# A change to a kernel

A Trainium2 kernel in Tile for eight cores. Each change is traced through the code before it is run; then its result is given, and at the end why.

## The inputs

From the reference program:

~~~python
kernel_name = 'mk_sandwich_d1_jaxref_r4_25b3a3'
~~~

The reference program's inputs, by name, type and shape, before any split over the cores:

~~~text
L0_attn_x: bfloat16 [16, 512, 256]
L0_attn_proj_local: bfloat16 [256, 256]
L0_attn_proj_global: bfloat16 [256, 256]
L0_attn_Wl_in: bfloat16 [768, 256]
L0_attn_bl_in: bfloat16 [768]
L0_attn_Wl_out: bfloat16 [256, 256]
L0_attn_bl_out: bfloat16 [256]
L0_attn_Wg_in: bfloat16 [768, 256]
L0_attn_bg_in: bfloat16 [768]
L0_attn_Wg_out: bfloat16 [256, 256]
L0_attn_bg_out: bfloat16 [256]
L0_attn_fusion_w: bfloat16 [2]
L0_attn_ln_gamma: bfloat16 [256]
L0_attn_ln_beta: bfloat16 [256]
L0_ffn_w_router: bfloat16 [256, 32]
L0_ffn_w_gate: bfloat16 [32, 256, 256]
L0_ffn_w_up: bfloat16 [32, 256, 256]
L0_ffn_w_down: bfloat16 [32, 256, 256]
~~~

## The kernel

This version passes the check below. Parts that the changes do not touch are left out, as marked.

~~~python
import numpy as np
import ml_dtypes
import concourse.bass as bass
from concourse import mybir
from concourse.libnrt import PhysicalAddress, get_dma_mask_from_physical, logical_to_physical_core_id
F32 = mybir.dt.float32
BF = mybir.dt.bfloat16
I32 = mybir.dt.int32
U32 = mybir.dt.uint32
ACT = mybir.ActivationFunctionType
OP = mybir.AluOpType
AX = mybir.AxisListType
# ... lines 13 to 18 stand in the diff
        "L0_ffn_w_gate": (ax, None, None),
        "L0_ffn_w_up": (ax, None, None),
        "L0_ffn_w_down": (ax, None, None),
    }
def kernel(tc, ins, outs):
    nc = tc.nc
    bf = ml_dtypes.bfloat16
    pid = nc.partition_id()
    out = outs[0]
    rr, qq = np.meshgrid(np.arange(128), np.arange(128), indexing="ij")
    cb = np.zeros((128, 1024), np.float32)
    cb[:, 0:128] = np.eye(128)
    cb[:, 128:256] = rr <= qq
    cb[:, 256:384] = rr > qq
    cb[:, 384:512] = rr > qq
    cb[:, 512:640] = np.where(rr > qq, np.e, 1.0)
    cb[:, 640:768] = (rr // 16) == (qq // 16)
# ... lines 36 to 41 stand in the diff
    cf[:, 2] = np.arange(128)
    cf[:, 3] = 1e-5
    cf[:, 8:40] = np.arange(32)[None]
    cf[:, 40:50] = np.arange(10)[None]
    cf[:, 52:56] = 5000.0 - 1.0 + CAP * np.arange(4)[None]
    cf[:, 64:128] = np.arange(64)[None]
    cf[:, 128:160] = -0.5
    cf_d = nc.inline_tensor(cf, name="c_f32")
    pc = np.zeros((8, 128, 32), np.float32)
    for r in range(8):
        pc[r, :, 0:4] = 4 * r + np.arange(4)[None]
# ... lines 53 to 61 stand in the diff
        tc.tile_pool(name="big", bufs=1) as bp,
        tc.tile_pool(name="pt", bufs=6) as ptp,
        tc.tile_pool(name="psS", bufs=2, space=bass.MemoryType.PSUM) as psS,
        tc.tile_pool(name="psO", bufs=2, space=bass.MemoryType.PSUM) as psO,
        tc.tile_pool(name="psM", bufs=1, space=bass.MemoryType.PSUM) as psM,
        tc.tile_pool(name="psQ", bufs=1, space=bass.MemoryType.PSUM) as psQ,
    ):
        def misc():
            return psM.tile([128, 512], F32, name="misc")
        def miscq():
            return psQ.tile([128, 512], F32, name="miscq")
        def miscb(shape):
            return psM.tile(shape, BF, name="misc")
        xs = cp.tile([128, 8, 256], BF, name="xs")
        xv = ins["L0_attn_x"].rearrange("b s d -> (b s) d").rearrange("(w r t p) d -> r p w t d", w=4, r=8, t=2, p=128)
        def load_x(w):
            nc.sync.dma_start(out=xs[:, 2 * w:2 * w + 2, :], in_=xv[bass.ds(pid, 1), :, w].rearrange("a p t d -> (a p) t d"))
        nc.scalar.preload_act_table_set("natural_log_exp_and_others")
        cbt = cp.tile([128, 1024], BF, name="cbt")
        nc.scalar.dma_start(out=cbt[:], in_=cb_d[:, :])
        ident = cbt[:, 0:128]
        incl = cbt[:, 128:256]
        names = ("local", "global")
        proj = [cp.tile([128, 2, 256], BF, name=f"proj{t}") for t in range(2)]
        win = [cp.tile([128, 6, 256], BF, name=f"win{t}") for t in range(2)]
# ... lines 87 to 99 left out
        cft = cp.tile([128, 256], F32, name="cft")
        nc.gpsimd.dma_start(out=cft[:], in_=cf_d[:, :])
        fw = cp.tile([128, 2], BF, name="fw")
        nc.gpsimd.dma_start(out=fw[:], in_=ins["L0_attn_fusion_w"].rearrange("(o d) -> o d", o=1).to_broadcast([128, 2]))
# ... lines 104 to 111 left out
        nc.gpsimd.dma_start(out=gam[:], in_=ins["L0_attn_ln_gamma"].rearrange("(o d) -> o d", o=1).to_broadcast([128, 256]))
        bet = cp.tile([128, 256], BF, name="bet")
        nc.gpsimd.dma_start(out=bet[:], in_=ins["L0_attn_ln_beta"].rearrange("(o d) -> o d", o=1).to_broadcast([128, 256]))
        wr = cp.tile([128, 2, 32], BF, name="wr")
        nc.sync.dma_start(out=wr[:], in_=ins["L0_ffn_w_router"].rearrange("(i p) e -> p i e", p=128))
        pct = cp.tile([128, 32], F32, name="pct")
        nc.sync.dma_start(out=pct[:], in_=pc_d[bass.ds(pid, 1)].rearrange("a p c -> (a p) c"))
# ... lines 119 to 124 stand in the diff
        nc.vector.memset(onesf[:], 1.0)
        land_t = cp.tile([128, 16640], BF, name="land")
        land = land_t[:, 0:16384]
        V = [land_t[:, 12288 + t * 2176:12288 + (t + 1) * 2176].rearrange("p (t h d) -> p t h d", t=8, h=16) for t in range(2)]
# ... lines 129 to 132 left out
        zw = cp.tile([128, 512], BF, name="zw")
        nc.vector.memset(zw[:], 0.0)
        for _ in range(10):
            ps = psS.tile([128, 2, 512], F32, name="S")
# ... lines 137 to 142 stand in the diff
        bcol = [cp.tile([128, 6], F32, name=f"bcol{t}") for t in range(2)]
# ... lines 144 to 156 stand in the diff
                    transp(ps[:, j, n, :], win[ty][:, n, j * 128:(j + 1) * 128])
                if j == 0:
                    nc.vector.tensor_copy(out=wT[:, j, :].rearrange("p (n d) -> p n d", n=6), in_=ps[:, j, 0:6, :])
                else:
                    nc.scalar.copy(out=wT[:, j, :].rearrange("p (n d) -> p n d", n=6), in_=ps[:, j, 0:6, :])
            pb = misc()
            for n in range(6):
                nc.tensor.matmul(pb[:, n:n + 1], lhsT=binr[ty][:, n * 128:(n + 1) * 128], rhs=ones[0:1, 0:1], start=True, stop=True, skip_group_check=True)
            nc.vector.tensor_scalar(out=bcol[ty][:, 0:2], in0=pb[:, 0:2], scalar1=0.25, scalar2=None, op0=OP.mult)
            nc.vector.tensor_copy(out=bcol[ty][:, 2:6], in_=pb[:, 2:6])
            for i in range(2):
                S = psS.tile([128, 2, 512], F32, name="S")
                for j in range(2):
                    nc.tensor.matmul(S[:, 0, 0:256], lhsT=pT[:, j, i * 128:(i + 1) * 128], rhs=wT[:, j, 0:256], start=(j == 0), stop=(j == 1))
                nc.scalar.mul(wf[ty][:, i, 0:256], S[:, 0, 0:256], 0.25)
                for j in range(2):
                    nc.tensor.matmul(S[:, 1, :], lhsT=pT[:, j, i * 128:(i + 1) * 128], rhs=wT[:, j, 256:768], start=(j == 0), stop=(j == 1))
# ... lines 174 to 191 left out
        def bound_flag():
# ... lines 193 to 205 left out
            po = misc()
# ... lines 207 to 211 left out
        def out_weights():
# ... lines 213 to 216 left out
            fe = wp.tile([128, 2], F32, name="fe")
# ... lines 218 to 248 left out
        def rsqrt_of(var_ap, n, nm, eps=1e-5):
# ... lines 250 to 254 left out
        def stats2(srcs, nm):
            m = wp.tile([128, len(srcs), 2], F32, name="mv" + nm)
            for k, s in enumerate(srcs):
                st = wp.tile([128, 6], F32, name="st")
                nc.vector.bn_stats(out=st[:], in_=s)
                nc.vector.bn_aggr(out=m[:, k, :], in_=st[:])
            return m, rsqrt_of(m[:, :, 1], len(srcs), nm)
# ... lines 262 to 272 left out
            ps = psQ.tile([128, 2, 2, 128], BF, name="miscq")
# ... lines 274 to 279 left out
        def qkv(w, ty, xT):
            ws = slice(w * 256, (w + 1) * 256)
# ... lines 282 to 317 left out
        def local_unit(t, a):
            ts_ = slice(t * 128, (t + 1) * 128)
            S = psS.tile([128, 2, 512], F32, name="S")
            for c in range(2):
                for jj in range(2):
                    j = 2 * a + jj
                    pr = slice(32 * j, 32 * j + 32)
# ... lines 325 to 335 left out
        def global_unit(g, c, a, kt):
            qs = slice(g * 256, (g + 1) * 256)
            ks = slice(g * 256 + kt * 128, g * 256 + (kt + 1) * 128)
            S = psS.tile([128, 2, 512], F32, name="S")
            for jj in range(2):
                j = 2 * a + jj
                pr = slice(32 * j, 32 * j + 32)
                nc.tensor.matmul(S[:, jj, :], lhsT=KT[1][pr, c, ks], rhs=QE[1][pr, c, :, qs], start=True, stop=True, skip_group_check=True)
            P = expo(S)
            Pv = P[:].rearrange("p j (e h q) -> p (j e) h q", e=2, h=2)[:, :, kt, :]
            nc.gpsimd.tensor_tensor(out=Pv, in0=Pv, in1=cbt[:, 512:640].unsqueeze(1).to_broadcast([128, 4, 128]), op=OP.mult)
            return P
        def global_pv(g, c, a, Ps, po):
            for hf in range(2):
                for jj in range(2):
                    for e in range(2):
                        h = 8 * c + 2 * (2 * a + jj) + e
# ... lines 353 to 370 stand in the diff
            nc.vector.memset(mrow[:, 1, 0:128], 0.0)
            nc.vector.tensor_copy(out=mrow[:, 0, 0:128], in_=cbt[:, 896:1024])
            nc.vector.tensor_copy(out=mrow[:, 1, 128:256], in_=cbt[:, 896:1024])
            nc.vector.memset(ON[:, 0:2], 0.0)
            for w in range(4):
                xT = xln(w)
                ONs = scratch(ye, 2048, (2, 2, 256))
                for ty in range(2):
                    ps = miscq()
                    for c in range(2):
                        for i in range(2):
                            nc.tensor.matmul(ps[:, c * 256:(c + 1) * 256], lhsT=wf[ty][:, i, c * 128:(c + 1) * 128], rhs=xT[:, i, :], start=(i == 0), stop=(i == 1), skip_group_check=True)
                    qs_ = scratch(G, 512, (2, 256))
                    nc.vector.tensor_tensor(out=qs_, in0=ps[:].rearrange("p (c d) -> p c d", c=2), in1=bcol[ty][:, 0:2].unsqueeze(2).to_broadcast([128, 2, 256]), op=OP.add)
                    qe = scratch(ye, 0, (2, 2, 256))
# ... lines 386 to 399 left out
                    for qt in range(2):
                        kts = [qt] if ty == 0 else [0, 1]
                        k0, n = kts[0] * 128, 128 * len(kts)
                        for c in range(2):
                            for a in range(2):
                                S = psS.tile([128, 2, 512], F32, name="S")
# ... lines 406 to 409 left out
                                for e in range(2):
                                    for jj in range(2):
                                        j = 2 * a + jj
                                        pr = slice(32 * j, 32 * j + 32)
# ... lines 414 to 420 left out
                                pp = miscb([128, 4, 2, 128])
# ... lines 422 to 446 left out
        x1a = cp.tile([128, 8, 256], F32, name="x1a")
        ha = cp.tile([128, 8, 256], BF, name="ha")
        gate = cp.tile([128, 8], F32, name="gate")
        shift = cp.tile([128, 8], F32, name="shift")
        idf = cp.tile([128, 8], F32, name="idf")
        idsf = cp.tile([128, 4, 16], BF, name="idsf")
        every_t, idb_t, last = {}, {}, {}
        def post(w):
            t0 = 2 * w
            def pm(shape, dt):
                return (psM if w < 3 else psS).tile(shape, dt, name="misc" if w < 3 else "S")
            ps = pm([128, 2, 4, 128], BF)
            for k in range(2):
                for ty in range(2):
                    for c in range(2):
                        transp(ps[:, k, ty * 2 + c, :], ON[:, t0 + k, ty, c * 128:(c + 1) * 128])
            OT = bp.tile([128, 2, 4, 128], BF, name="OT")
            nc.vector.tensor_copy(out=OT[:], in_=ps[:])
            f = pm([128, 512], F32)
            for k in range(2):
                fk = f[:, k * 256:(k + 1) * 256]
                for ty in range(2):
                    for c in range(2):
# ... lines 470 to 476 stand in the diff
            for k in range(2):
                nc.vector.scalar_tensor_tensor(out=z3[:, k, :], in0=z2[:, k, :], scalar=r[:, k:k + 1], in1=bet[:], op0=OP.mult, op1=OP.add)
            m, r = stats2([z3[:, k, :] for k in range(2)], "lnB")
            nc.vector.scalar_tensor_tensor(out=shift[:, t0:t0 + 2], in0=m[:, :, 0], scalar=-1.0, in1=r[:], op0=OP.mult, op1=OP.mult)
            for k in range(2):
                nc.vector.scalar_tensor_tensor(out=x1a[:, t0 + k, :], in0=z3[:, k, :], scalar=r[:, k:k + 1], in1=xs[:, t0 + k, :], op0=OP.mult, op1=OP.add)
            m, r = stats2([x1a[:, t0 + k, :] for k in range(2)], "lnC")
            for k in range(2):
                nc.vector.tensor_scalar(out=ha[:, t0 + k, :], in0=x1a[:, t0 + k, :], scalar1=m[:, k, 0:1], scalar2=r[:, k:k + 1], op0=OP.subtract, op1=OP.mult)
            nc.sync.dma_start(out=rows_d[w][:, :].rearrange("(t p) d -> p t d", p=128), in_=ha[:, t0:t0 + 2, :])
            ps = pm([128, 2, 2, 128], BF)
            for k in range(2):
                for c in range(2):
                    transp(ps[:, k, c, :], ha[:, t0 + k, c * 128:(c + 1) * 128])
# ... lines 491 to 493 left out
            for k in range(2):
                for c in range(2):
                    nc.tensor.matmul(lg[:, k * 32:k * 32 + 32], lhsT=hT[:, k, c, :], rhs=wr[:, c, :], start=(c == 0), stop=(c == 1), skip_group_check=True)
# ... lines 497 to 506 left out
            transp(pi[:], idb[:])
            mine = wp.tile([2, 128], BF, name="mine")
            nc.vector.tensor_copy(out=mine[:], in_=pi[:])
            every = cp.tile([2, 8, 128], BF, name=f"every{w}")
# ... lines 511 to 517 stand in the diff
                inc2 = cc.remote_dma_broadcast_einops(dst, src, remote_sem=rv2, repeat="R c -> S (R c)")
                cc.wait_inc(rv, inc, acquire=[every[:]])
                cc.wait_inc(rv2, inc2, acquire=[dst])
            nm = wp.tile([128, 2], F32, name="nm")
            nc.vector.tensor_scalar(out=nm[:], in0=mx[:, :, 0], scalar1=-1.0, scalar2=None, op0=OP.mult)
            ex = bp.tile([128, 2, 32], F32, name="ex")
            se = wp.tile([128, 2], F32, name="se")
            for k in range(2):
                last["act"] = nc.scalar.activation(out=ex[:, k, :], in_=ls[:, k, :], func=ACT.Exp, bias=nm[:, k:k + 1], accum_out=se[:, k:k + 1])
# ... lines 527 to 557 stand in the diff
            nc.vector.tensor_tensor(out=s4[:], in0=ppv, in1=cft[:, 52:56].unsqueeze(1).to_broadcast([128, 16, 4]), op=OP.add)
            nc.vector.tensor_tensor(out=s4[:], in0=s4[:], in1=v[:], op=OP.mult)
            zs = wp.tile([128, 16], F32, name="zs")
            nc.vector.reduce_sum(out=zs[:], in_=s4[:], axis=AX.X)
            si = wp.tile([128, 16], I32, name="si")
            nc.vector.tensor_scalar(out=si[:], in0=zs[:], scalar1=-5000.0, scalar2=None, op0=OP.add)
            hi = wp.tile([128, 16], I32, name="hi")
            nc.vector.tensor_scalar(out=hi[:], in0=si[:], scalar1=7, scalar2=None, op0=OP.arith_shift_right)
            lo = wp.tile([128, 16], I32, name="lo")
            nc.vector.tensor_scalar(out=lo[:], in0=si[:], scalar1=127, scalar2=None, op0=OP.bitwise_and)
            lof = wp.tile([128, 16], BF, name="lof")
# ... lines 569 to 610 stand in the diff
            nc.vector.tensor_tensor(out=pr[:], in0=ppv, in1=oho[:], op=OP.mult)
            po = wp.tile([128, 2], F32, name="posv")
            nc.vector.reduce_sum(out=po[:], in_=pr[:], axis=AX.X)
            ii = wp.tile([128, 2], I32, name="ii")
            nc.vector.tensor_copy(out=ii[:], in_=io)
            i3 = wp.tile([128, 2], I32, name="i3")
# ... lines 617 to 630 stand in the diff
        qkv(0, 0, xT)
        fold(1)
        qkv(0, 1, xT)
        for w in range(1, 4):
            xstat(w)
        yg = cp.tile([128, 8, 256], BF, name="yg")
        for w in range(4):
# ... lines 638 to 643 left out
            def flush():
                u, P = pend.pop(0)
                if u[0] == "l":
                    if u[2] == 0:
                        st["po"] = psO.tile([128, 16, 17], F32, name="po")
# ... lines 649 to 662 left out
            for k, u in enumerate(units):
# ... lines 664 to 671 left out
                if k == 2 and w > 0:
                    if w == 1:
                        bad = nc.values_load(bad_i[:], min_val=0, max_val=1)
                        with tc.If(bad == 1):
# ... lines 676 to 678 left out
                    nxt = xln(w + 1)
                    qkv(w + 1, 0, nxt)
                if w == 0 and k == 6:
# ... lines 682 to 687 stand in the diff
                if k == 9 and w > 1:
                    route_own(w - 2)
            while pend:
                flush()
        post(3)
# ... lines 693 to 769 stand in the diff
~~~

## The check

Each version is built for the chip and then run in the instruction-level simulator with its race detector on. The run must end, and the outputs must be finite and agree with the reference within bounds. A version can fail by a data race, a semaphore race, a deadlock, NaN or inf, wrong values, a read of memory that it has not written, or a refusal by the build. The simulator fills memory that was never written with NaN and refuses most reads of bytes that still belong to an earlier tile. Tile gives a tile its slot at its first write; tiles of one tag take their slots in the order in which the code first writes them, while other ready work may be reordered; a deadlock over slots is found when the kernel is built.

## Change 1, to the kernel above

~~~diff
--- before.py
+++ after.py
@@ -13,6 +13,7 @@
 GROUPS = [list(range(8))]
 CAP = 320
 SAFE = 76.0
+PASS_MAX = 128.0
 def input_shard_spec():
     ax = ("core_a", "core_b", "hbm")
     return {
@@ -36,6 +37,7 @@
     cb[:, 768:896] = np.arange(128)[None]
     cb[:, 896:1024] = qq > rr
     cb_d = nc.inline_tensor(cb.astype(bf), name="c_bf")
+    io_d = nc.inline_tensor(np.broadcast_to(np.repeat(np.arange(128), 16)[None], (128, 2048)).astype(bf), name="c_iota")
     cf = np.zeros((128, 256), np.float32)
     cf[:, 0] = (np.arange(128) % 32 < 16)
     cf[:, 1] = (np.arange(128) % 32 >= 16)
@@ -53,9 +55,12 @@
         pc[r, :, 16:32] = (np.arange(16) < 2 * r)[None]
     pc_d = nc.inline_tensor(pc, name="c_core")
     rows_d = [nc.dram_tensor(f"rows{w}", [256, 256], BF) for w in range(4)]
-    T = nc.dram_tensor("tokens_all", [8192, 256], BF)
+    TA = nc.dram_tensor("tokens_early", [6144, 256], BF)
+    TB = nc.dram_tensor("tokens_late", [2048, 256], BF)
     Fl = nc.dram_tensor("f_local", [1280, 256], BF)
     Fa = nc.dram_tensor("f_all", [10240, 256], BF)
+    FlB = nc.dram_tensor("f_local_late", [1536, 256], BF)
+    FaB = nc.dram_tensor("f_all_late", [12288, 256], BF)
     with (
         tc.tile_pool(name="const", bufs=1) as cp,
         tc.tile_pool(name="work", bufs=2) as wp,
@@ -119,6 +124,7 @@
         wg = cp.tile([128, 4, 2, 256], BF, name="wg")
         wu = cp.tile([128, 4, 2, 256], BF, name="wu")
         wd = cp.tile([128, 4, 2, 256], BF, name="wd")
+        iotar = cp.tile([128, 128, 16], BF, name="iotar")
         ones = cp.tile([128, 128], BF, name="ones")
         nc.gpsimd.memset(ones[:], 1.0)
         onesf = cp.tile([1, 128], F32, name="onesf")
@@ -137,6 +143,18 @@
             nc.tensor.matmul(ps[:, 0, :], lhsT=zw[:, 0:128], rhs=zw[:], start=True, stop=True, skip_group_check=True)
         def transp(dst, src, k=128):
             nc.tensor.transpose(dst, src, ident[0:k, 0:k])
+        G = cp.tile([128, 10, 256], BF, name="G")
+        hTe = cp.tile([128, 2, 1280], BF, name="hTe")
+        aT = cp.tile([128, 2, 1280], BF, name="aT")
+        ye = cp.tile([128, 4, 3, 256], BF, name="ye")
+        def scratch(tile, off, shape):
+            n = int(np.prod(shape))
+            letters = "abc"[:len(shape)]
+            flat = tile[:].rearrange("p x y -> p (x y)") if len(tile[:].shape) == 3 else tile[:].rearrange("p x y z -> p (x y z)")
+            v = flat[:, off:off + n]
+            if len(shape) == 1:
+                return v
+            return v.rearrange(f"p ({' '.join(letters)}) -> p {' '.join(letters)}", **{l: k for l, k in zip(letters, shape)})
         wf = [cp.tile([128, 2, 768], BF, name=f"wf{t}") for t in range(2)]
         wo_t = [cp.tile([128, 2, 256], BF, name=f"wo{t}") for t in range(2)]
         oTt = [cp.tile([128, 2, 256], BF, name=f"woT{t}") for t in range(2)]
@@ -144,13 +162,13 @@
         bvc = [cp.tile([128, 2], BF, name=f"bvc{t}") for t in range(2)]
         gmax = cp.tile([128, 2, 2], F32, name="gmax")
         def fold(ty):
-            pT = bp.tile([128, 2, 256], BF, name="pT")
-            wT = bp.tile([128, 2, 768], BF, name="wT")
+            pT = scratch(hTe, 512 * ty, (2, 256))
+            wT = scratch(ye, 1536 * ty, (2, 768))
             ps = psQ.tile([128, 2, 2, 128], BF, name="miscq")
             for j in range(2):
                 for i in range(2):
                     transp(ps[:, j, i, :], proj[ty][:, i, j * 128:(j + 1) * 128])
-            nc.scalar.copy(out=pT[:].rearrange("p j (i d) -> p j i d", i=2), in_=ps[:])
+            nc.scalar.copy(out=pT.rearrange("p j (i d) -> p j i d", i=2), in_=ps[:])
             ps = psS.tile([128, 2, 8, 128], BF, name="S")
             for j in range(2):
                 for n in range(6):
@@ -353,18 +371,6 @@
                         for kt in range(2):
                             vv = Ve[:, g, h, :] if (hf == 0 and kt == 1) else V[1][:, 2 * g + kt, h, :]
                             nc.tensor.matmul(po[:, hf * 8 + h - 8 * c, :], lhsT=Ps[kt][:, jj, e * 256 + hf * 128:e * 256 + (hf + 1) * 128], rhs=vv, start=(kt == 0), stop=(kt == 1), skip_group_check=True)
-        G = cp.tile([128, 10, 256], BF, name="G")
-        hTe = cp.tile([128, 2, 1280], BF, name="hTe")
-        aT = cp.tile([128, 2, 1280], BF, name="aT")
-        ye = cp.tile([128, 4, 3, 256], BF, name="ye")
-        def scratch(tile, off, shape):
-            n = int(np.prod(shape))
-            letters = "abc"[:len(shape)]
-            flat = tile[:].rearrange("p x y -> p (x y)") if len(tile[:].shape) == 3 else tile[:].rearrange("p x y z -> p (x y z)")
-            v = flat[:, off:off + n]
-            if len(shape) == 1:
-                return v
-            return v.rearrange(f"p ({' '.join(letters)}) -> p {' '.join(letters)}", **{l: k for l, k in zip(letters, shape)})
         def exact_attention():
             mrow = scratch(G, 0, (2, 256))
             nc.vector.memset(mrow, 1.0)
@@ -470,7 +476,7 @@
                         nc.tensor.matmul(fk, lhsT=OT[:, k, ty * 2 + c, :], rhs=wo_t[ty][:, c, :], start=(ty == 0 and c == 0), stop=False, skip_group_check=True)
                 nc.tensor.matmul(fk, lhsT=ident, rhs=fbase[:, t0 + k, :], start=False, stop=True, skip_group_check=True)
             m, r = stats2([f[:, k * 256:(k + 1) * 256] for k in range(2)], "lnA")
-            z2 = wp.tile([128, 2, 256], F32, name="z2")
+            z2 = bp.tile([128, 2, 256], F32, name="z2")
             z3 = wp.tile([128, 2, 256], BF, name="z3")
             for k in range(2):
                 nc.vector.scalar_tensor_tensor(out=z2[:, k, :], in0=f[:, k * 256:(k + 1) * 256], scalar=m[:, k, 0:1], in1=gam[:], op0=OP.subtract, op1=OP.mult)
@@ -511,7 +517,7 @@
             every_t[w] = every
             idb_t[w] = idb
             src = rows_d[w][:, :].rearrange("a b -> (a b)")
-            dst = T[w * 2048:(w + 1) * 2048, :].rearrange("a b -> (a b)")
+            dst = (TA[w * 2048:(w + 1) * 2048, :] if w < 3 else TB[:, :]).rearrange("a b -> (a b)")
             with tc.collective(replica_groups=GROUPS, shared_outs=[every[:], dst], sems=2) as cc:
                 rv, rv2 = cc.sems
                 inc = cc.remote_dma_broadcast_einops(every[:], mine[:], remote_sem=rv, repeat="R p f -> S p R f")
@@ -527,31 +533,42 @@
             nc.vector.reciprocal(out=gate[:, t0:t0 + 2], in_=se[:])
         cum4 = cp.tile([128, 4], F32, name="cum4")
         gacc = cp.tile([128, 2, 10], F32, name="gacc")
-        def route_own(w):
+        def step_ids(w):
             nc.vector.tensor_copy(out=idf[:, 2 * w:2 * w + 2], in_=idb_t[w][:])
             pe = psQ.tile([128, 8, 2], BF, name="miscq")
             for r8 in range(8):
                 transp(pe[:, r8, :], every_t[w][:, r8, :], k=2)
             nc.vector.tensor_copy(out=idsf[:, w, :].rearrange("p (r t) -> p r t", r=8), in_=pe[:])
-            iw = idsf[:, w, :]
             oh = wp.tile([128, 16, 4], BF, name="oh4")
-            nc.vector.tensor_tensor(out=oh[:], in0=iw.unsqueeze(2).to_broadcast([128, 16, 4]), in1=pct[:, 0:4].unsqueeze(1).to_broadcast([128, 16, 4]), op=OP.is_equal)
+            nc.vector.tensor_tensor(out=oh[:], in0=idsf[:, w, :].unsqueeze(2).to_broadcast([128, 16, 4]), in1=pct[:, 0:4].unsqueeze(1).to_broadcast([128, 16, 4]), op=OP.is_equal)
+            return oh
+        def ranks(oh, ppv, base):
+            nc.tensor.matmul(ppv, lhsT=incl, rhs=oh[:], start=True, stop=False, skip_group_check=True)
+            if base is not None:
+                nc.tensor.matmul(ppv, lhsT=ones[:], rhs=base[:].unsqueeze(1).to_broadcast([128, 16, 4]), start=False, stop=False, skip_group_check=True)
+            for t in range(15):
+                nc.tensor.matmul(ppv[:, t + 1:16, :], lhsT=ones[:], rhs=oh[:, t:t + 1, :].to_broadcast([128, 15 - t, 4]), start=False, stop=(t == 14), skip_group_check=True)
+        def one_hot(lof):
+            A = bp.tile([128, 128, 16], BF, name="A")
+            for q in range(4):
+                qs4 = slice(32 * q, 32 * q + 32)
+                nc.vector.tensor_tensor(out=A[:, qs4, :], in0=lof.unsqueeze(1).to_broadcast([128, 32, 16]), in1=iotar[:, qs4, :], op=OP.is_equal)
+            return A
+        def counts_bf():
+            cbf = wp.tile([128, 4], BF, name="cbf")
+            nc.vector.tensor_copy(out=cbf[:], in_=cum4[:])
+            return cbf
+        def route_own(w):
+            oh = step_ids(w)
             pp = miscq()
             ppv = pp[:, 0:64].rearrange("p (t e) -> p t e", t=16)
-            nc.tensor.matmul(ppv, lhsT=incl, rhs=oh[:], start=True, stop=False, skip_group_check=True)
-            if w > 0:
-                cbf = wp.tile([128, 4], BF, name="cbf")
-                nc.vector.tensor_copy(out=cbf[:], in_=cum4[:])
-                nc.tensor.matmul(ppv, lhsT=ones[:], rhs=cbf[:].unsqueeze(1).to_broadcast([128, 16, 4]), start=False, stop=False, skip_group_check=True)
-            for t in range(15):
-                nc.tensor.matmul(ppv[:, t + 1:16, :], lhsT=ones[:], rhs=oh[:, t:t + 1, :].to_broadcast([128, 15 - t, 4]), start=False, stop=(t == 14), skip_group_check=True)
-            if w < 3:
-                sm = wp.tile([128, 4], F32, name="sm4")
-                nc.vector.reduce_sum(out=sm[:], in_=oh[:].rearrange("p t e -> p e t"), axis=AX.X)
-                if w == 0:
-                    nc.vector.tensor_copy(out=cum4[:], in_=sm[:])
-                else:
-                    nc.vector.tensor_tensor(out=cum4[:], in0=cum4[:], in1=sm[:], op=OP.add)
+            ranks(oh, ppv, counts_bf() if w > 0 else None)
+            sm = wp.tile([128, 4], F32, name="sm4")
+            nc.vector.reduce_sum(out=sm[:], in_=oh[:].rearrange("p t e -> p e t"), axis=AX.X)
+            if w == 0:
+                nc.vector.tensor_copy(out=cum4[:], in_=sm[:])
+            else:
+                nc.vector.tensor_tensor(out=cum4[:], in0=cum4[:], in1=sm[:], op=OP.add)
             v = wp.tile([128, 16, 4], F32, name="v4")
             nc.vector.scalar_tensor_tensor(out=v[:], in0=ppv, scalar=float(CAP), in1=oh[:], op0=OP.is_le, op1=OP.mult)
             s4 = wp.tile([128, 16, 4], F32, name="s4")
@@ -569,42 +586,83 @@
             nc.vector.tensor_copy(out=lof[:], in_=lo[:])
             hif = wp.tile([128, 16], F32, name="hif")
             nc.vector.tensor_copy(out=hif[:], in_=hi[:])
+            A = one_hot(lof[:])
             m1 = bp.tile([128, 16, 10], F32, name="m1")
             nc.vector.tensor_tensor(out=m1[:], in0=hif[:].unsqueeze(2).to_broadcast([128, 16, 10]), in1=cft[:, 40:50].unsqueeze(1).to_broadcast([128, 16, 10]), op=OP.is_equal)
             VV = bp.tile([128, 16, 2, 10], BF, name="VV")
             nc.vector.tensor_tensor(out=VV[:, :, 0, :], in0=m1[:], in1=cft[:, 64 + 16 * w:80 + 16 * w].unsqueeze(2).to_broadcast([128, 16, 10]), op=OP.mult)
             nc.vector.tensor_scalar(out=VV[:, :, 1, :], in0=m1[:], scalar1=cft[:, 2:3], scalar2=None, op0=OP.mult)
-            A = bp.tile([128, 16, 128], BF, name="A")
-            for q4 in range(4):
-                nc.vector.tensor_tensor(out=A[:, 4 * q4:4 * q4 + 4, :], in0=lof[:, 4 * q4:4 * q4 + 4].unsqueeze(2).to_broadcast([128, 4, 128]), in1=cbt[:, 768:896].unsqueeze(1).to_broadcast([128, 4, 128]), op=OP.is_equal)
             pM = miscq()
             pMv = pM[:, 0:20].rearrange("p (a b) -> p a b", a=2)
             for t in range(16):
-                nc.tensor.matmul(pMv, lhsT=A[:, t, :], rhs=VV[:, t, :, :], start=(t == 0), stop=(t == 15), skip_group_check=True)
+                nc.tensor.matmul(pMv, lhsT=A[:, :, t], rhs=VV[:, t, :, :], start=(t == 0), stop=(t == 15), skip_group_check=True)
             if w == 0:
                 nc.vector.tensor_copy(out=gacc[:], in_=pMv)
             else:
                 nc.vector.tensor_tensor(out=gacc[:], in0=gacc[:], in1=pMv, op=OP.add)
-        ohs = land_t[:, 0:2048].rearrange("p (w t e) -> p w t e", w=4, t=16)
-        i32b = cp.tile([128, 32], BF, name="i32b")
-        nc.gpsimd.tensor_copy(out=i32b[:], in_=cft[:, 8:40])
+        def to_index(src, n, nm):
+            gi = cp.tile([128, n], F32, name="gi" + nm)
+            gidx = cp.tile([128, n], I32, name="gidx" + nm)
+            nc.vector.scalar_tensor_tensor(out=gi[:], in0=src[:, 0, :], scalar=128.0, in1=src[:, 1, :], op0=OP.mult, op1=OP.add)
+            nc.vector.tensor_copy(out=gidx[:], in_=gi[:])
+            return gidx
+        zl = cp.tile([128, 16], F32, name="zl")
+        VL = cp.tile([128, 16, 2, 4], BF, name="VL")
+        def route_late():
+            oh = step_ids(3)
+            pp = miscq()
+            ppv = pp[:, 0:64].rearrange("p (t e) -> p t e", t=16)
+            cbf = counts_bf()
+            pc4 = pp[:, 64:68]
+            nc.tensor.matmul(pc4, lhsT=ones[:], rhs=cbf[:], start=True, stop=True, skip_group_check=True)
+            ranks(oh, ppv, None)
+            rem = wp.tile([128, 4], F32, name="rem4")
+            nc.vector.tensor_scalar(out=rem[:], in0=pc4, scalar1=-1.0, scalar2=float(CAP), op0=OP.mult, op1=OP.add)
+            v = wp.tile([128, 16, 4], F32, name="v4")
+            nc.vector.tensor_tensor(out=v[:], in0=ppv, in1=rem[:].unsqueeze(1).to_broadcast([128, 16, 4]), op=OP.is_le)
+            s4 = wp.tile([128, 16, 4], F32, name="s4")
+            nc.vector.tensor_tensor(out=s4[:], in0=ppv, in1=oh[:], op=OP.mult)
+            nc.vector.tensor_tensor(out=s4[:], in0=s4[:], in1=v[:], op=OP.mult)
+            nc.vector.reduce_sum(out=zl[:], in_=s4[:], axis=AX.X)
+            nc.vector.tensor_tensor(out=VL[:, :, 0, :], in0=oh[:], in1=cft[:, 64:80].unsqueeze(2).to_broadcast([128, 16, 4]), op=OP.mult)
+            nc.vector.tensor_scalar(out=VL[:, :, 1, :], in0=oh[:], scalar1=cft[:, 2:3], scalar2=None, op0=OP.mult)
+        def late_index(j):
+            lof = wp.tile([128, 16], BF, name="lof")
+            nc.vector.tensor_scalar(out=lof[:], in0=zl[:], scalar1=-1.0 - 128.0 * j, scalar2=None, op0=OP.add)
+            A = one_hot(lof[:])
+            pM = miscq()
+            pMv = pM[:, 0:8].rearrange("p (a b) -> p a b", a=2)
+            for t in range(16):
+                nc.tensor.matmul(pMv, lhsT=A[:, :, t], rhs=VL[:, t, :, :], start=(t == 0), stop=(t == 15), skip_group_check=True)
+            gl = wp.tile([128, 2, 4], F32, name="gl")
+            nc.vector.tensor_copy(out=gl[:], in_=pMv)
+            return to_index(gl, 4, f"l{j}")
+        ohs = cp.tile([128, 4, 32, 16], BF, name="ohs")
         pctb = cp.tile([128, 16], BF, name="pctb")
         nc.gpsimd.tensor_copy(out=pctb[:], in_=pct[:, 16:32])
         sidx = cp.tile([128, 8], I32, name="sidx")
+        bad2_i = cp.tile([1, 1], I32, name="bad2_i")
         def route_home(w):
-            iw = idsf[:, w, :]
             oh = ohs[:, w]
-            nc.vector.tensor_tensor(out=oh, in0=iw.unsqueeze(2).to_broadcast([128, 16, 32]), in1=i32b[:].unsqueeze(1).to_broadcast([128, 16, 32]), op=OP.is_equal)
-            om = bp.tile([128, 16, 32], BF, name="om")
-            nc.vector.tensor_tensor(out=om[:], in0=oh, in1=pctb[:].unsqueeze(2).to_broadcast([128, 16, 32]), op=OP.mult)
+            nc.vector.tensor_tensor(out=oh, in0=idsf[:, w, :].unsqueeze(1).to_broadcast([128, 32, 16]), in1=iotar[:, 0:32, :], op=OP.is_equal)
+            om = bp.tile([128, 32, 16], BF, name="om")
+            nc.vector.tensor_tensor(out=om[:], in0=oh, in1=pctb[:].unsqueeze(1).to_broadcast([128, 32, 16]), op=OP.mult)
             io = idf[:, 2 * w:2 * w + 2]
             oho = wp.tile([128, 2, 32], BF, name="oho")
             nc.vector.tensor_tensor(out=oho[:], in0=io.unsqueeze(2).to_broadcast([128, 2, 32]), in1=cft[:, 8:40].unsqueeze(1).to_broadcast([128, 2, 32]), op=OP.is_equal)
             pp = miscq()
             ppv = pp[:, 0:64].rearrange("p (t e) -> p t e", t=2)
+            pc = pp[:, 64:96]
+            pn = pp[:, 96:128]
+            early = [ohs[:, v, :, t] for v in range(w) for t in range(16)]
+            if w == 3:
+                for q, src in enumerate(early):
+                    nc.tensor.matmul(pc, lhsT=ones[:], rhs=src, start=(q == 0), stop=(q == 47), skip_group_check=True)
+                for t in range(16):
+                    nc.tensor.matmul(pn, lhsT=ones[:], rhs=ohs[:, 3, :, t], start=(t == 0), stop=(t == 15), skip_group_check=True)
+                early = []
             nc.tensor.matmul(ppv, lhsT=incl, rhs=oho[:], start=True, stop=False, skip_group_check=True)
-            prev = [om[:, t, :] for t in range(16)] + [ohs[:, v, t, :] for v in range(w) for t in range(16)]
-            for src in prev:
+            for src in [om[:, :, t] for t in range(16)] + early:
                 nc.tensor.matmul(ppv, lhsT=ones[:], rhs=src.unsqueeze(1).to_broadcast([128, 2, 32]), start=False, stop=False, skip_group_check=True)
             nc.tensor.matmul(ppv[:, 1, :], lhsT=ones[:], rhs=oho[:, 0, :], start=False, stop=True, skip_group_check=True)
             pr = bp.tile([128, 2, 32], F32, name="pr")
@@ -617,14 +675,143 @@
             nc.vector.tensor_scalar(out=i3[:], in0=ii[:], scalar1=3, scalar2=None, op0=OP.bitwise_and)
             i4 = wp.tile([128, 2], I32, name="i4")
             nc.vector.tensor_scalar(out=i4[:], in0=ii[:], scalar1=2, scalar2=None, op0=OP.arith_shift_right)
+            n = CAP if w < 3 else 128
             f3 = wp.tile([128, 2], F32, name="f3")
-            nc.vector.tensor_scalar(out=f3[:], in0=i3[:], scalar1=8.0 * CAP, scalar2=-1.0, op0=OP.mult, op1=OP.add)
+            nc.vector.tensor_scalar(out=f3[:], in0=i3[:], scalar1=8.0 * n, scalar2=(-1.0 if w < 3 else 0.0), op0=OP.mult, op1=OP.add)
             f4 = wp.tile([128, 2], F32, name="f4")
-            nc.vector.scalar_tensor_tensor(out=f4[:], in0=i4[:], scalar=float(CAP), in1=f3[:], op0=OP.mult, op1=OP.add)
-            nc.vector.tensor_tensor(out=f4[:], in0=f4[:], in1=po[:], op=OP.add)
+            nc.vector.scalar_tensor_tensor(out=f4[:], in0=i4[:], scalar=float(n), in1=f3[:], op0=OP.mult, op1=OP.add)
+            tot = po
+            if w == 3:
+                cn = wp.tile([128, 64], F32, name="cn")
+                nc.vector.tensor_copy(out=cn[:], in_=pp[:, 64:128])
+                nc.vector.tensor_tensor(out=pr[:], in0=oho[:], in1=cn[:, 0:32].unsqueeze(1).to_broadcast([128, 2, 32]), op=OP.mult)
+                cc_ = wp.tile([128, 2], F32, name="cc_")
+                nc.vector.reduce_sum(out=cc_[:], in_=pr[:], axis=AX.X)
+                tot = wp.tile([128, 2], F32, name="tot")
+                nc.vector.tensor_tensor(out=tot[:], in0=cc_[:], in1=po[:], op=OP.add)
+                rm = wp.tile([1, 32], F32, name="rm")
+                nc.vector.tensor_scalar(out=rm[:], in0=cn[0:1, 0:32], scalar1=-1.0, scalar2=float(CAP), op0=OP.mult, op1=OP.add)
+                nc.vector.tensor_tensor(out=rm[:], in0=rm[:], in1=cn[0:1, 32:64], op=OP.min)
+                mxn = wp.tile([1, 1], F32, name="mxn")
+                nc.vector.reduce_max(out=mxn[:], in_=rm[:], axis=AX.X)
+                nc.vector.tensor_scalar(out=bad2_i[:], in0=mxn[:], scalar1=PASS_MAX, scalar2=None, op0=OP.is_gt)
+                r1 = wp.tile([128, 2], I32, name="r1")
+                nc.vector.tensor_scalar(out=r1[:], in0=po[:], scalar1=-1.0, scalar2=None, op0=OP.add)
+                rj = wp.tile([128, 2], I32, name="rj")
+                nc.vector.tensor_scalar(out=rj[:], in0=r1[:], scalar1=7, scalar2=None, op0=OP.arith_shift_right)
+                rl = wp.tile([128, 2], I32, name="rl")
+                nc.vector.tensor_scalar(out=rl[:], in0=r1[:], scalar1=127, scalar2=None, op0=OP.bitwise_and)
+                nc.vector.scalar_tensor_tensor(out=f4[:], in0=rj[:], scalar=4096.0, in1=f4[:], op0=OP.mult, op1=OP.add)
+                nc.vector.tensor_tensor(out=f4[:], in0=f4[:], in1=rl[:], op=OP.add)
+            else:
+                nc.vector.tensor_tensor(out=f4[:], in0=f4[:], in1=po[:], op=OP.add)
             rej = wp.tile([128, 2], F32, name="rej")
-            nc.vector.tensor_scalar(out=rej[:], in0=po[:], scalar1=float(CAP), scalar2=100000.0, op0=OP.is_gt, op1=OP.mult)
+            nc.vector.tensor_scalar(out=rej[:], in0=tot[:], scalar1=float(CAP), scalar2=100000.0, op0=OP.is_gt, op1=OP.mult)
             nc.vector.tensor_tensor(out=sidx[:, 2 * w:2 * w + 2], in0=f4[:], in1=rej[:], op=OP.add)
+        def early_pass(gidx):
+            done = 0
+            def gather(b):
+                nc.gpsimd.indirect_dma_start(out=G[:, b, :], out_offset=None, in_=TA[:, :], in_offset=bass.IndirectOffsetOnAxis(ap=gidx[:, b:b + 1], axis=0))
+                ps = miscb([128, 2, 128])
+                for c in range(2):
+                    transp(ps[:, c, :], G[:, b, c * 128:(c + 1) * 128])
+                nc.scalar.copy(out=hTe[:, :, b * 128:(b + 1) * 128], in_=ps[:])
+            def ffn(e):
+                es = slice(e * CAP, (e + 1) * CAP)
+                for f in range(2):
+                    S = psS.tile([128, 2, 512], F32, name="S")
+                    for k, wt in enumerate((wg, wu)):
+                        for c in range(2):
+                            nc.tensor.matmul(S[:, k, 0:CAP], lhsT=wt[:, e, c, f * 128:(f + 1) * 128], rhs=hTe[:, c, es], start=(c == 0), stop=(c == 1), skip_group_check=True)
+                    sg = wp.tile([128, CAP], BF, name="sg")
+                    nc.scalar.activation(out=sg[:], in_=S[:, 0, 0:CAP], func=ACT.Silu)
+                    nc.vector.tensor_tensor(out=aT[:, f, es], in0=sg[:], in1=S[:, 1, 0:CAP], op=OP.mult)
+                for j in range(3):
+                    n = min(128, CAP - j * 128)
+                    py = psO.tile([128, 256], F32, name="po")
+                    for f in range(2):
+                        nc.tensor.matmul(py[0:n, :], lhsT=aT[:, f, e * CAP + j * 128:e * CAP + j * 128 + n], rhs=wd[:, e, f, :], start=(f == 0), stop=(f == 1), skip_group_check=True)
+                    if j == 1:
+                        nc.vector.tensor_copy(out=ye[0:n, e, j, :], in_=py[0:n, :])
+                    else:
+                        nc.scalar.copy(out=ye[0:n, e, j, :], in_=py[0:n, :])
+                fe = Fl[e * CAP:(e + 1) * CAP, :]
+                nc.sync.dma_start(out=fe[0:256, :].rearrange("(j p) d -> p j d", p=128), in_=ye[:, e, 0:2, :])
+                nc.sync.dma_start(out=fe[256:320, :], in_=ye[0:64, e, 2, :])
+                return fcc.remote_dma_broadcast_einops(fas[e], fe.rearrange("a b -> (a b)"), remote_sem=fcc.sems[e], repeat="R c -> S (R c)")
+            fas = [Fa[e * 8 * CAP:(e + 1) * 8 * CAP, :].rearrange("a b -> (a b)") for e in range(4)]
+            with tc.collective(replica_groups=GROUPS, shared_outs=fas, sems=4) as fcc:
+                for e in range(4):
+                    need = -(-(e + 1) * CAP // 128)
+                    while done < need:
+                        gather(done)
+                        done += 1
+                    inc = ffn(e)
+                    fcc.wait_inc(fcc.sems[e], inc, acquire=[fas[e]])
+        GL = scratch(win[0], 0, (4, 256))
+        hL = win[1][:, 0:4, :].rearrange("p a b -> p (a b)").rearrange("p (c n) -> p c n", c=2)
+        aL = scratch(wf[0], 0, (2, 512))
+        yL = scratch(wf[1], 0, (4, 256))
+        def late_pass(j):
+            gidx = late_index(j)
+            fas = [FaB[j * 4096 + e * 1024:j * 4096 + (e + 1) * 1024, :].rearrange("a b -> (a b)") for e in range(4)]
+            with tc.collective(replica_groups=GROUPS, shared_outs=fas, sems=4) as fcc:
+                for e in range(4):
+                    es = slice(e * 128, (e + 1) * 128)
+                    nc.gpsimd.indirect_dma_start(out=GL[:, e, :], out_offset=None, in_=TB[:, :], in_offset=bass.IndirectOffsetOnAxis(ap=gidx[:, e:e + 1], axis=0))
+                    ps = miscb([128, 2, 128])
+                    for c in range(2):
+                        transp(ps[:, c, :], GL[:, e, c * 128:(c + 1) * 128])
+                    nc.vector.tensor_copy(out=hL[:, :, es], in_=ps[:])
+                    S = psS.tile([128, 2, 512], F32, name="S")
+                    for k, wt in enumerate((wg, wu)):
+                        for f in range(2):
+                            for c in range(2):
+                                nc.tensor.matmul(S[:, k, f * 128:(f + 1) * 128], lhsT=wt[:, e, c, f * 128:(f + 1) * 128], rhs=hL[:, c, es], start=(c == 0), stop=(c == 1), skip_group_check=True)
+                    sg = wp.tile([128, 256], BF, name="sgl")
+                    nc.scalar.activation(out=sg[:], in_=S[:, 0, 0:256], func=ACT.Silu)
+                    nc.vector.tensor_tensor(out=aL[:, :, es], in0=sg[:].rearrange("p (f n) -> p f n", f=2), in1=S[:, 1, 0:256].rearrange("p (f n) -> p f n", f=2), op=OP.mult)
+                    py = psO.tile([128, 256], F32, name="po")
+                    for f in range(2):
+                        nc.tensor.matmul(py[:], lhsT=aL[:, f, es], rhs=wd[:, e, f, :], start=(f == 0), stop=(f == 1), skip_group_check=True)
+                    last["act"] = nc.scalar.copy(out=yL[:, e, :], in_=py[:])
+                    fe = FlB[j * 512 + e * 128:j * 512 + (e + 1) * 128, :]
+                    nc.sync.dma_start(out=fe, in_=yL[:, e, :])
+                    inc = fcc.remote_dma_broadcast_einops(fas[e], fe.rearrange("a b -> (a b)"), remote_sem=fcc.sems[e], repeat="R c -> S (R c)")
+                    fcc.wait_inc(fcc.sems[e], inc, acquire=[fas[e]])
+        ob = cp.tile([128, 8, 256], BF, name="ob")
+        def home(t):
+            src, n = (Fa, 10240) if t < 6 else (FaB, 12288)
+            nc.gpsimd.indirect_dma_start(out=yg[:, t, :], out_offset=None, in_=src[:, :], in_offset=bass.IndirectOffsetOnAxis(ap=sidx[:, t:t + 1], axis=0), bounds_check=n - 1, oob_is_err=False)
+        def finalize(t):
+            h2 = wp.tile([128, 256], F32, name="h2")
+            nc.vector.scalar_tensor_tensor(out=h2[:], in0=yg[:, t, :], scalar=gate[:, t:t + 1], in1=ha[:, t, :], op0=OP.mult, op1=OP.add)
+            m, r = stats2([h2[:]], "lnE")
+            o2 = wp.tile([128, 256], F32, name="o2")
+            nb = wp.tile([128, 1], F32, name="nb")
+            nc.vector.scalar_tensor_tensor(out=nb[:], in0=m[:, 0, 0:1], scalar=r[:], in1=shift[:, t:t + 1], op0=OP.mult, op1=OP.subtract)
+            nc.vector.tensor_scalar(out=o2[:], in0=h2[:], scalar1=r[:], scalar2=nb[:], op0=OP.mult, op1=OP.subtract)
+            nc.vector.tensor_tensor(out=ob[:, t, :], in0=o2[:], in1=x1a[:, t, :], op=OP.add)
+        outv = out.rearrange("b s d -> (b s) d").rearrange("(w r t p) d -> w p r t d", w=4, r=8, t=2, p=128)
+        landv = land.rearrange("p (w r t d) -> p w r t d", w=4, r=8, t=2)
+        def send(ws):
+            dsts = [landv[:, w] for w in ws]
+            with tc.collective(replica_groups=GROUPS, shared_outs=dsts, sems=len(ws)) as cc:
+                cc.wait_entry_barrier(synchronizes=dsts)
+                for q, w in enumerate(ws):
+                    nc.scalar.dma_start(out=outv[w][:, 0], in_=ob[:, 2 * w:2 * w + 2, :])
+                for arm in tc.SwitchCoreId([mybir.EngineType.Pool]):
+                    rank = arm.logical % 8
+                    phys = [logical_to_physical_core_id(arm.logical - rank + r, arm.pa.node_id, trn_type="TRN2") for r in range(8)]
+                    masks = [get_dma_mask_from_physical(phys[r], phys[0]) for r in range(8)]
+                    for q, w in enumerate(ws):
+                        if rank == 0:
+                            cc.wait_inc(cc.sems[q], sum(bin(m).count("1") for m in masks[1:]), acquire=[landv[:, w]])
+                        else:
+                            pa = PhysicalAddress.from_phys(phys[0])
+                            cc.remote_dma(landv[:, w, rank], ob[:, 2 * w:2 * w + 2, :], remote_sem=cc.sems[q], pid=pa.pnc, routing_id=pa.rid, dma_engine_mask=masks[rank])
+                for w in ws:
+                    nc.sync.dma_start(out=outv[w][:, 1:8].rearrange("p r t d -> p (r t) d"), in_=landv[:, w, 1:8].rearrange("p r t d -> p (r t) d"))
         fold(0)
         xstat(0)
         xT = xln(0)
@@ -682,6 +869,7 @@
                     out_weights()
                     for t, n in ((wg, "gate"), (wu, "up"), (wd, "down")):
                         nc.sync.dma_start(out=t[:], in_=ins[f"L0_ffn_w_{n}"].rearrange("e (i p) f -> p e i f", p=128))
+                    nc.sync.dma_start(out=iotar[:].rearrange("p s t -> p (s t)"), in_=io_d[:, :])
                     nc.gpsimd.memset(yg[:], 0.0)
                 if k == 7 and w < 3:
                     qkv(w + 1, 1, nxt)
@@ -693,77 +881,26 @@
         with tc.issue_after(last["act"].ins):
             nc.scalar.preload_act_table_set("silu_and_others")
         route_own(2)
-        route_own(3)
-        gi = cp.tile([128, 10], F32, name="gi")
-        gidx = cp.tile([128, 10], I32, name="gidx")
-        nc.vector.scalar_tensor_tensor(out=gi[:], in0=gacc[:, 0, :], scalar=128.0, in1=gacc[:, 1, :], op0=OP.mult, op1=OP.add)
-        nc.vector.tensor_copy(out=gidx[:], in_=gi[:])
-        def gather(b):
-            nc.gpsimd.indirect_dma_start(out=G[:, b, :], out_offset=None, in_=T[:, :], in_offset=bass.IndirectOffsetOnAxis(ap=gidx[:, b:b + 1], axis=0))
-            ps = miscb([128, 2, 128])
-            for c in range(2):
-                transp(ps[:, c, :], G[:, b, c * 128:(c + 1) * 128])
-            nc.vector.tensor_copy(out=hTe[:, :, b * 128:(b + 1) * 128], in_=ps[:])
-        def ffn(e):
-            es = slice(e * CAP, (e + 1) * CAP)
-            for f in range(2):
-                S = psS.tile([128, 2, 512], F32, name="S")
-                for k, wt in enumerate((wg, wu)):
-                    for c in range(2):
-                        nc.tensor.matmul(S[:, k, 0:CAP], lhsT=wt[:, e, c, f * 128:(f + 1) * 128], rhs=hTe[:, c, es], start=(c == 0), stop=(c == 1), skip_group_check=True)
-                sg = wp.tile([128, CAP], BF, name="sg")
-                nc.scalar.activation(out=sg[:], in_=S[:, 0, 0:CAP], func=ACT.Silu)
-                nc.vector.tensor_tensor(out=aT[:, f, es], in0=sg[:], in1=S[:, 1, 0:CAP], op=OP.mult)
-            for j in range(3):
-                n = min(128, CAP - j * 128)
-                py = psO.tile([128, 256], F32, name="po")
-                for f in range(2):
-                    nc.tensor.matmul(py[0:n, :], lhsT=aT[:, f, e * CAP + j * 128:e * CAP + j * 128 + n], rhs=wd[:, e, f, :], start=(f == 0), stop=(f == 1), skip_group_check=True)
-                last["act"] = nc.scalar.copy(out=ye[0:n, e, j, :], in_=py[0:n, :])
-            fe = Fl[e * CAP:(e + 1) * CAP, :]
-            nc.sync.dma_start(out=fe[0:256, :].rearrange("(j p) d -> p j d", p=128), in_=ye[:, e, 0:2, :])
-            nc.sync.dma_start(out=fe[256:320, :], in_=ye[0:64, e, 2, :])
-            src = fe.rearrange("a b -> (a b)")
-            dst = Fa[e * 8 * CAP:(e + 1) * 8 * CAP, :].rearrange("a b -> (a b)")
-            return fcc.remote_dma_broadcast_einops(dst, src, remote_sem=fcc.sems[e], repeat="R c -> S (R c)")
-        done = 0
-        fas = [Fa[e * 8 * CAP:(e + 1) * 8 * CAP, :].rearrange("a b -> (a b)") for e in range(4)]
-        with tc.collective(replica_groups=GROUPS, shared_outs=fas, sems=4) as fcc:
-            for e in range(4):
-                need = -(-(e + 1) * CAP // 128)
-                while done < need:
-                    gather(done)
-                    done += 1
-                inc = ffn(e)
-                fcc.wait_inc(fcc.sems[e], inc, acquire=[fas[e]])
-        for w in range(4):
+        gidx = to_index(gacc, 10, "a")
+        early_pass(gidx)
+        for w in range(3):
             route_home(w)
+        route_late()
+        late_pass(0)
+        route_home(3)
         with tc.issue_after(last["act"].ins):
             nc.scalar.preload_act_table_set("natural_log_exp_and_others")
-        ob = cp.tile([128, 8, 256], BF, name="ob")
-        for t in range(8):
-            nc.gpsimd.indirect_dma_start(out=yg[:, t, :], out_offset=None, in_=Fa[:, :], in_offset=bass.IndirectOffsetOnAxis(ap=sidx[:, t:t + 1], axis=0), bounds_check=10239, oob_is_err=False)
-            h2 = wp.tile([128, 256], F32, name="h2")
-            nc.vector.scalar_tensor_tensor(out=h2[:], in0=yg[:, t, :], scalar=gate[:, t:t + 1], in1=ha[:, t, :], op0=OP.mult, op1=OP.add)
-            m, r = stats2([h2[:]], "lnE")
-            o2 = wp.tile([128, 256], F32, name="o2")
-            nb = wp.tile([128, 1], F32, name="nb")
-            nc.vector.scalar_tensor_tensor(out=nb[:], in0=m[:, 0, 0:1], scalar=r[:], in1=shift[:, t:t + 1], op0=OP.mult, op1=OP.subtract)
-            nc.vector.tensor_scalar(out=o2[:], in0=h2[:], scalar1=r[:], scalar2=nb[:], op0=OP.mult, op1=OP.subtract)
-            nc.vector.tensor_tensor(out=ob[:, t, :], in0=o2[:], in1=x1a[:, t, :], op=OP.add)
-        outv = out.rearrange("b s d -> (b s) d").rearrange("(w r t p) d -> w p r t d", w=4, r=8, t=2, p=128)
-        landv = land.rearrange("p (w r t d) -> p w r t d", w=4, r=8, t=2)
-        with tc.collective(replica_groups=GROUPS, shared_outs=[land], sems=4) as cc:
-            cc.wait_entry_barrier(synchronizes=[land])
-            for w in range(4):
-                nc.scalar.dma_start(out=outv[w][:, 0], in_=ob[:, 2 * w:2 * w + 2, :])
-                for arm in tc.SwitchCoreId([mybir.EngineType.Pool]):
-                    rank = arm.logical % 8
-                    phys = [logical_to_physical_core_id(arm.logical - rank + r, arm.pa.node_id, trn_type="TRN2") for r in range(8)]
-                    masks = [get_dma_mask_from_physical(phys[r], phys[0]) for r in range(8)]
-                    if rank == 0:
-                        cc.wait_inc(cc.sems[w], sum(bin(m).count("1") for m in masks[1:]), acquire=[landv[:, w]])
-                    else:
-                        pa = PhysicalAddress.from_phys(phys[0])
-                        cc.remote_dma(landv[:, w, rank], ob[:, 2 * w:2 * w + 2, :], remote_sem=cc.sems[w], pid=pa.pnc, routing_id=pa.rid, dma_engine_mask=masks[rank])
-                nc.sync.dma_start(out=outv[w][:, 1:8].rearrange("p r t d -> p (r t) d"), in_=landv[:, w, 1:8].rearrange("p r t d -> p (r t) d"))
+        for t in range(6):
+            home(t)
+        bad2 = nc.values_load(bad2_i[:], min_val=0, max_val=1)
+        with tc.If(bad2 == 1):
+            late_pass(1)
+            late_pass(2)
+        for t in range(6, 8):
+            home(t)
+        for t in range(6):
+            finalize(t)
+        send([0, 1, 2])
+        for t in range(6, 8):
+            finalize(t)
+        send([3])
~~~

### Trace

1. The hunks in order:
 - `PASS_MAX` and `c_iota`, value s at flat position 16s+t.
 - DRAM: `T` splits into `TA` (6144 rows) and `TB` (2048); `FlB` and `FaB` are new.
 - `iotar` is new, 4096 bytes per partition.
 - `G`, `hTe`, `aT`, `ye` and `scratch` move up; `fold` takes `pT` and `wT` from `hTe` and `ye`.
 - `z2` moves to `bp`; the post broadcast goes to `TA` or `TB`.
 - Routing is rewritten: `step_ids`, `ranks`, `one_hot`, `route_late`, `late_index`. `ohs` leaves `land_t`.
 - `route_home` gets a w=3 branch and `bad2_i`.
 - `early_pass`, `late_pass`, `home`, `finalize` and `send` are new or reshaped.
 - `iotar` is loaded at w=0, k=6; the tail is reordered around a conditional.

2. Fold. `ye` holds 3072 elements per partition, and `scratch(ye, 1536 * ty, (2, 768))` takes 0..1536 and 1536..3072. `hTe` holds 2560; the slices are 0..512 and 512..1024. Do later users collide? They are the same tiles under the same names, so Tile tracks the dependency and orders it. The two `fold` calls do not overlap each other.

3. Space. Gains: `iotar` 4096, the private `ohs` 4096, `sgl` 2×512, `VL` 256, `cn` 2×256, and small ones. Losses: `pT` 1024, `wT` 3072, one `z2` buffer 2048, `i32b` 64. `A` and `om` keep their size. Net growth is a few KiB. The total cannot be formed, since allocations are left out.

4. `iotar`. Who writes it before `one_hot`? `nc.sync.dma_start(out=iotar[:].rearrange("p s t -> p (s t)"), in_=io_d[:, :])` stands at w=0, k=6. The first read is `route_own(0)` at w=2, k=9, so the order is write then read on one tile. `iotar[p,s,t]=s`, hence `A[p,s,t]=(lof[p,t]==s)`, and `lhsT=A[:, :, t]` is [128,128] with a 16-element step, inside the range the Trainium skill gives for fast weight load.

5. Late ranks in PSUM. `pc4` (columns 64..67) has start and stop in one matmul; then `ranks` starts columns 0..63 of the same bank. Does that start destroy `pc4`? The Trainium skill's PSUM page says first_mm clears the written bits over the bank, not the data; `pc4` is finished and only read afterwards. In `ranks`, the `incl` matmul covers all 64 columns, then t=0 adds to tiles 1..15, t=7 to 8..15, and t=14 to tile 15 only.

6. `route_home(3)` opens three groups in one bank. `pc` runs q=0..47 and stops at 47, matching 3×16 entries; `pn` runs 16; `ppv` starts last. Each group closes before the next opens. For w<3, `pc` and `pn` are neither written nor read. `cn` copies columns 64..127, exactly the two finished groups.

7. DVE operands. `v` reads `ppv` from PSUM with `rem` from SBUF; `s4` reads `ppv` with `oh`; `cn` copies one PSUM source. No instruction has two PSUM tensor inputs, and no GpSimd instruction touches PSUM.

8. Late index values. `TB` row = 256R + 128t + p. `VL` carries `cft[:, 64:80]` (0..15) and p, giving 128·t16 + p, at most 2047. `zl`=0 gives `lof`=-1, which matches nothing at j=0; rank 1 gives 0 and rank 128 gives 127. Larger ranks give 128 or more, and bf16 rounding cannot pull those below 128. Empty slots become row 0, a valid row. Early indices are at most 47·128+127 = 6143, inside `TA`.

9. Return index. Sender: `FaB[j*4096+e*1024+R*128+slot]`. Receiver: `f4` = i3·1024 + i4·128 + rj·4096 + rl, with i3 = id&3 and i4 = id>>2. Id 13 with in-step rank 130 gives 1024+384+4096+1, and expert 13 is core 3, e=1, pass 1, slot 1. They agree. `tot` adds the early count for the CAP test, matching `rem = CAP - pc4`. Rejected rows add 100000, past the bound 12287, and leave the zero of `yg`.

10. Unwritten `FaB`. Can an accepted row be read while pass 1 is skipped? Then its in-step rank exceeds 128 with early count c and c+rank ≤ 320, so min(320-c, n) > 128 and `bad2_i` is 1. The contrapositive closes the read. Three passes hold 384, at least CAP. Every entry of `pc` and `pn` sums over all tokens of all cores, so every core gets the same `bad2` and enters the conditional collectives together.

11. Late buffers. `GL` uses 1024 elements of `win[0]`, `hL` 1024 of `win[1]` as (2,512), `aL` and `yL` 1024 of the 1536 in `wf`. Their last attention readers come earlier and stay tracked. In `S`, each f and k group runs c=0,1 to the end before the next start in its bank; `S[:, k, 0:256]` is fully written before Silu and the product read it.

12. Slots. `pe`, `pp` and `pM` share the single `miscq` slot, but each is read out before the next is written: `ppv` ends at `s4` before `late_index` writes `pM`. `gl` leaves PSUM before `to_index`. The one-slot `A` is rewritten only after its sixteen matmuls. No cycle is seen.

13. Activation tables. `last["act"]` is the copy in `late_pass(0)`, then the log/exp set is preloaded. A taken conditional would run Silu after that; the Trainium skill says the back end places a load before every activation that needs one.

14. `land`. Removing `ohs` from `land_t[:, 0:2048]` raises who now writes those bytes, because every rank runs the copy of `landv[:, w, 1:8]`. The views over 0..12288 lie in left-out lines, so this stays unsettled; no printed line shows a hole.

15. `send([0, 1, 2])` and `send([3])` each own their semaphores, one per w, and each has its entry barrier over its own slices. Rank 0 waits once per semaphore for the summed mask bits, and `acquire=[landv[:, w]]` orders the outgoing DMA. The slices 0..12288 and 12288..16384 are disjoint, and every core issues them in the same order.

16. Weighing. No step reached a certain fault. The riskiest new access is `home(6)` reading `FaB` after a conditionally skipped pass, closed by `PASS_MAX` against `min(CAP - c, n)` in `bad2_i`. Remaining doubt rests on the space total, the collective inside the conditional, and the unseen `land` views. The forecast is a pass.

Verdict before the run: it passes the check (chance of passing: 69 in 100).

### Result

The version failed with a semaphore race.

~~~text
concourse.bass_interp.WorkerRaceCondition: Worker process crashed during simulation: 2 (exit code 1), 4 (exit code 1), 6 (exit code 1), 8 (exit code 1)
Worker 2 raised bass_rust.SemaphoreRace: Pool (I-5570) waits for semaphore $255 monotonic_255 >= 112, which can be met by core 2 (I-5568) (incremented it to 98), core 4 (I-5568) (incremented it to 100), core 3 (I-5568) (incremented it to 102), core 1 (I-5568) (incremented it to 104), core 6 (I-5568) (incremented it to 106), core 0 (I-5568) (incremented it to 108), core 7 (I-5568) (incremented it to 110), core 5 (I-5568) (incremented it to 112) and also by core 3 (I-5568) (incremented it to 102), core 1 (I-5568) (incremented it to 104), core 6 (I-5568) (incremented it to 106), core 0 (I-5568) ( [cut]
(The other workers' errors are in this exception's `raised`, and on stderr.)
~~~

## Trying a fix

The message sets a Pool wait on `$255` for 112 against eight increments of 2 from `I-5568` (98 to 112) and against a second list, cut off, that begins at core 3's 102. So later increments could replace those of cores 2 and 4. 112 is seven rounds of 16: four posts, `early_pass`, `late_pass(0)`, then likely the entry round of `send([0, 1, 2])` with the `If` skipped. In that collective only rank 0 receives data. Another rank thus learns nothing of a peer's entry wait, and its entry signal for `send([3])` may reach a peer before a slower core's first one. The change split one final collective into two. A repair needs one entry round for all four steps; merging keeps the early sends without an added exchange.

~~~diff
--- before.py
+++ after.py
@@ -795,9 +795,6 @@
         outv = out.rearrange("b s d -> (b s) d").rearrange("(w r t p) d -> w p r t d", w=4, r=8, t=2, p=128)
         landv = land.rearrange("p (w r t d) -> p w r t d", w=4, r=8, t=2)
-        def send(ws):
-            dsts = [landv[:, w] for w in ws]
-            with tc.collective(replica_groups=GROUPS, shared_outs=dsts, sems=len(ws)) as cc:
-                cc.wait_entry_barrier(synchronizes=dsts)
-                for q, w in enumerate(ws):
+        def send(cc, ws):
+                for w in ws:
                     nc.scalar.dma_start(out=outv[w][:, 0], in_=ob[:, 2 * w:2 * w + 2, :])
                 for arm in tc.SwitchCoreId([mybir.EngineType.Pool]):
@@ -805,10 +802,10 @@
                     phys = [logical_to_physical_core_id(arm.logical - rank + r, arm.pa.node_id, trn_type="TRN2") for r in range(8)]
                     masks = [get_dma_mask_from_physical(phys[r], phys[0]) for r in range(8)]
-                    for q, w in enumerate(ws):
+                    for w in ws:
                         if rank == 0:
-                            cc.wait_inc(cc.sems[q], sum(bin(m).count("1") for m in masks[1:]), acquire=[landv[:, w]])
+                            cc.wait_inc(cc.sems[w], sum(bin(m).count("1") for m in masks[1:]), acquire=[landv[:, w]])
                         else:
                             pa = PhysicalAddress.from_phys(phys[0])
-                            cc.remote_dma(landv[:, w, rank], ob[:, 2 * w:2 * w + 2, :], remote_sem=cc.sems[q], pid=pa.pnc, routing_id=pa.rid, dma_engine_mask=masks[rank])
+                            cc.remote_dma(landv[:, w, rank], ob[:, 2 * w:2 * w + 2, :], remote_sem=cc.sems[w], pid=pa.pnc, routing_id=pa.rid, dma_engine_mask=masks[rank])
                 for w in ws:
                     nc.sync.dma_start(out=outv[w][:, 1:8].rearrange("p r t d -> p (r t) d"), in_=landv[:, w, 1:8].rearrange("p r t d -> p (r t) d"))
@@ -901,6 +898,8 @@
         for t in range(6):
             finalize(t)
-        send([0, 1, 2])
-        for t in range(6, 8):
-            finalize(t)
-        send([3])
+        with tc.collective(replica_groups=GROUPS, shared_outs=[land], sems=4) as cc:
+            cc.wait_entry_barrier(synchronizes=[land])
+            send(cc, [0, 1, 2])
+            for t in range(6, 8):
+                finalize(t)
+            send(cc, [3])
~~~

One final collective has one entry round, as in the passing kernel, so no `send([3])` signal is left to stand in for a missing one. Each step keeps its own semaphore through `cc.sems[w]`, and the two `finalize` calls stay between the sends. No tile grows. The main doubt is the reading of 112: if it belongs to `late_pass(1)`, the fault remains. The conditional collectives or a later value fault may also have been hidden. Chance of passing: 72 in 100.

The patched version passed the check.

The pass confirms that one entry round over `[land]` removes the race; it does not confirm the count of rounds, which assumes a skipped conditional and no entry round in left-out lines. The patch was not run on a chip. "A repair needs one entry round for all four steps" is too strong: all-to-all evidence between two rounds would also do. It gives up the separate entry for the last slice; the early sends stay.

## Why change 1 failed

The rule that decides the case is a settled one: an increment that a `>=` wait did not count is safe when it is ordered after that wait, or after the increments that the wait counted. At a third core, a second entry signal was ordered after neither.

Before the change, the one-way gather to rank 0 was the last collective, so no entry signal followed it. The patched version restores that.

On a chip only the checker objects, as far as the print shows: if a core signals round eight only after passing round seven, all cores had already signalled ready (not run).

The trace in hindsight. Step 15 went wrong. It closed the pair with "every core issues them in the same order" and with separate semaphores and disjoint slices. It counted the semaphores in `cc.sems`, never the counter behind the two entry barriers, and took the same program order on each core for an order among signals that arrive from different cores. The printed code shows the gap. In the broadcasts every core receives from all eight, and a sender's data follows its own entry wait, so an access that waits for that data is evidence that all have passed that wait. Between the two `send` calls the other ranks get no such evidence.

Step 15 also says "Rank 0 waits once per semaphore". That `cc.wait_inc` executes nothing; it holds rank 0's later accesses to `landv[:, w]`.

Step 14 left the `land` bytes unsettled, and the patched version passes with them untouched. Step 16's doubt about collectives inside the conditional showed no fault: `late_pass(1)` and `late_pass(2)` stay as they were, though the run does not show whether that branch was taken.

To carry over. When collectives whose entry barriers wait on the same semaphore follow each other, check that a core's signal for the second is ordered, at every other core, after that core's first wait or after the increments which that wait counted. Hearing from each core, directly or through others, that it has passed the first barrier is enough; a gather to one rank gives the senders no such evidence.
